# A change to a kernel

A Trainium2 kernel in raw Bass. Each change is traced through the code before it is run; then its result is given, and at the end why.

## The inputs

The reference program's inputs, by name, type and shape:

~~~text
x: float32 [384, 1024]
src: int32 [6528]
dst: int32 [6528]
edge_type_5: int32 [6528]
L0_gnn_edge_type_weights: float32 [4]
L0_gnn_wq: float32 [1024, 1024]
L0_gnn_bq: float32 [1024]
L0_gnn_wk: float32 [1024, 1024]
L0_gnn_bk: float32 [1024]
L0_gnn_wv: float32 [1024, 1024]
L0_gnn_bv: float32 [1024]
L0_gnn_wiq: float32 [1024, 1024]
L0_gnn_biq: float32 [1024]
L0_gnn_wik: float32 [1024, 1024]
L0_gnn_bik: float32 [1024]
L0_gnn_wiv: float32 [1024, 1024]
L0_gnn_biv: float32 [1024]
L0_gnn_wo: float32 [1024, 1024]
L0_gnn_bo: float32 [1024]
~~~

## The kernel

This version passes the check below. Parts that the changes do not touch are left out, as marked.

~~~python
from contextlib import ExitStack
import numpy as np
import concourse.bass as bass
from concourse import mybir
F32 = mybir.dt.float32
F32R = mybir.dt.float32r
F16 = mybir.dt.float16
BF16 = mybir.dt.bfloat16
I32 = mybir.dt.int32
ALU = mybir.AluOpType
ACT = mybir.ActivationFunctionType
P = 128
N = 384
F = 1024
H = 16
D = F // H
NT = N // P
KT = F // P
PAIRS = H // 2
E = 6528
ET = E // P
EG = 4
GROUPS = -(-ET // EG)
DST_ROW = 64
NW = 3 + 3 + 1
SLABS = NW * KT
HALF = 512
GS = F // HALF
KS = KT // GS
RAW = 3
RING = 4
AHEAD = RING - 1
EPS = 1e-5
LOW = -3.0e38
SCALE = 1.0 / float(np.sqrt(D))
UNWRITTEN = -1.0
assert SCALE == 0.125 and H * D == F and ET * P == E
V0, VV0, Q0, K0, QK0, O0 = 0, KT, 2 * KT, 3 * KT, 4 * KT, 6 * KT
BQ, BK, BV, BIQ, BIK, BIV = (n * KT for n in range(6))
WARM = [18, 4, 3]
TILES_AHEAD = 3
UNITS_FROM = 2
CHAIN = (NT + ET) // 2
LATE = CHAIN - NT
UNIT_ORDER = [6, 0, 7, 1, 8, 2, 9, 3, 10, 4, 11, 5, 12]
assert 2 * CHAIN == NT + ET and LATE == 6 * EG and sorted(UNIT_ORDER) == list(range(GROUPS))
LO_ALL = QK0 + TILES_AHEAD + 3
def tiles_of(group):
    return range(group * EG, min((group + 1) * EG, ET))
def gat_kernel(nc, slabs, x, edge_cols, edge_rows, edge_weights, biases, bo, out):
    with ExitStack() as ctx:
        def sb(name, shape, dt):
            return ctx.enter_context(nc.sbuf_tensor(name, shape, dt))
        def sem(name):
            return ctx.enter_context(nc.semaphore(name))
        x_sb = sb("x_sb", [P, NT, F], F32)
        a_hi = sb("a_hi", [P, KT, N], F32R)
        a_lo = sb("a_lo", [P, KT, N], F32R)
# ... lines 59 to 63 left out
        raw = sb("raw", [P, RAW, F], F32)
        w_hi = sb("w_hi", [P, RING, F], F32R)
# ... lines 66 to 70 left out
        work = sb("work", [P, NT * N + N], F32)
        prob = sb("prob", [P, 3, NT, N], F32)
        pt_hi = sb("pt_hi", [P, NT, N], F32R)
        pt_lo = sb("pt_lo", [P, NT, N], F32R)
        work2 = sb("work2", [P, NT * N + N], F32)
        bias = sb("bias", [P, 6 * KT], F32)
        cols_i = sb("cols_i", [P, 3, ET], I32)
        cols = sb("cols", [P, 2, ET], F32)
        rows_i = sb("rows_i", [ET, 2, P], I32)
        rows = sb("rows", [ET, 2, P], F32)
        key_row = sb("key_row", [ET, P], F32)
        key = sb("key", [P, ET], F32)
        later = sb("later", [P, ET], F32)
        junk = sb("junk", [P, 2, P], BF16)
        key_dump = sb("key_dump", [P, ET], F32)
        live = sb("live", [P, ET], F32)
        cell = sb("cell", [P, ET], I32)
        dump = sb("dump", [P, ET], F32)
        self_cell = sb("self_cell", [P, NT], I32)
# ... lines 90 to 95 left out
        ident = sb("ident", [P, P], F32)
# ... lines 97 to 99 left out
        mean_var = sb("mean_var", [P, NT, 2], F32)
        var_eps = sb("var_eps", [P, NT], F32)
        minus_half = sb("minus_half", [P, NT], F32)
        rstd = sb("rstd", [P, NT], F32)
        shift = sb("shift", [P, NT], F32)
# ... lines 105 to 116 left out
        cells = [nc.dram_tensor(f"cells{c}", (N * N + P, 1), F32) for c in range(2)]
        key_rows = nc.dram_tensor("key_rows", (1, E), F32)
        def key_copy(pos):
            first, n = [(work2, 0), (work2, 4), (work2, 8), (work, 0), (work, 4), (work, 8), (prob, 19), (prob, 23),
                        (prob, 3), (prob, 7), (prob, 11), (prob, 15), (prob, 0)][pos], len(tiles_of(UNIT_ORDER[pos])) * P
            flat = prob[:, :, :, :].rearrange("p a t n -> p (a t n)") if first[0] is prob else first[0]
            return flat[:, first[1] * P:first[1] * P + n]
        def cell_rows(c):
            return cells[c][0:N * N, :].rearrange("(t p n) a -> p t (n a)", p=P, n=N)
        bank = [ctx.enter_context(nc.psum_tensor(f"bank{i}", [P, HALF], F32)) for i in range(8)]
        h_bank = [bank[5], bank[4], bank[7], bank[6], bank[0], bank[1], bank[2], bank[5]]
        tile_bank = bank[3:5]
        v2_bank = [bank[5:8], bank[0:3]]
        pair_bank = bank[3]
        head_bank = bank[4]
        cut = HALF + HALF // 2
        out_pieces = [(0, n, slice(0, HALF), bank[b][:, :]) for n, b in enumerate((3, 2, 5))]
        out_pieces += [(1, n, slice(HALF, F), bank[b][:, :]) for n, b in enumerate((6, 0))]
        out_pieces += [(1, 2, slice(HALF, cut), bank[1][:, 0:cut - HALF]), (1, 2, slice(cut, F), bank[7][:, 0:F - cut])]
        edges_in, rows_in, small_in, y_in = sem("edges_in"), sem("rows_in"), sem("small_in"), sem("y_in")
        ew_in = sem("ew_in")
        x_in = [[sem(f"x_in{t}_{b}") for b in range(2)] for t in range(NT)]
        slab_in = [sem(f"slab_in{r}") for r in range(RAW)]
        const_step, iota_ok, above_ok = sem("const_step"), sem("iota_ok"), sem("above_ok")
        dump_ok, ident_ok, fill_ok = sem("dump_ok"), sem("ident_ok"), sem("fill_ok")
        edge_step, rows_ok, key_row_ok, keys_out, later_ok, value_ok = (
            sem("edge_step"), sem("rows_ok"), sem("key_row_ok"), sem("keys_out"), sem("later_ok"), sem("value_ok"))
        keys_in = [sem(f"keys_in{i}") for i in range(GROUPS)]
        value_step, live_ok, cell_ok = sem("value_step"), sem("live_ok"), sem("cell_ok")
        filled = sem("filled")
        scattered = [sem(f"scattered{c}") for c in range(2)]
        mask_in = sem("mask_in")
        sp_step, sp_in, sp_exp, sp_ln, sp_ok = sem("sp_step"), sem("sp_in"), sem("sp_exp"), sem("sp_ln"), sem("sp_ok")
        mask_step, mask_ok = sem("mask_step"), sem("mask_ok")
        stats_step, stats_agg, var_ok, rstd_ok, shift_ok, h_ok = (
            sem("stats_step"), sem("stats_agg"), sem("var_ok"), sem("rstd_ok"), sem("shift_ok"), sem("h_ok"))
        h_step, h_last_ok = sem("h_step"), sem("h_last_ok")
        h_turned, h_hi, h_lo = sem("h_turned"), sem("h_hi"), sem("h_lo")
        half_hi, half_lo, early_hi = sem("half_hi"), sem("half_lo"), sem("early_hi")
        slab_hi, slab_lo, slab_lo_dve, slab_used = sem("slab_hi"), sem("slab_lo"), sem("slab_lo_dve"), sem("slab_used")
        tile_hi, tile_lo = sem("tile_hi"), sem("tile_lo")
        v2_done, v2_hi, v2_lo = sem("v2_done"), sem("v2_hi"), sem("v2_lo")
        score_done, masked = sem("score_done"), sem("masked")
        exp_done, inv_ok, prob_ok = sem("exp_done"), sem("inv_ok"), sem("prob_ok")
        pt_done, pt_hi_ok, pt_lo_ok = sem("pt_done"), sem("pt_hi_ok"), sem("pt_lo_ok")
        head_done, half_ok, head_sum, head_hi, head_lo = (
            sem("head_done"), sem("half_ok"), sem("head_sum"), sem("head_hi"), sem("head_lo"))
        y_ok, out_done, out_ok, stored = sem("y_ok"), sem("out_done"), sem("out_ok"), sem("stored")
        def score_bank(c):
            return bank[(0, 1, 7, 2, 5, 6)[c]]
        def pt_bank(h, m):
            return bank[((0, 1, 7), (2, 5, 6))[h % 2 if h < H - 4 else 0][m]]
        block = ctx.enter_context(nc.Block())
        def tile_place(t):
            stage, j = t // KT, t % KT
            if stage < 3:
                hi, lo, b = [(b_hi, b_lo, BV), (b_hi, b_lo, BQ), (c_hi, c_lo, BK)][stage]
                return hi[:, j, :], lo[:, j, :], b + j, tile_bank[t % 2]
            pair = (t - 3 * KT) // 2
            hi, lo, b = [(q2_hi, q2_lo, BIQ), (k2_hi, k2_lo, BIK)][t % 2]
            return hi[:, pair % 2, :], lo[:, pair % 2, :], b + pair, bank[4] if t - 3 * KT in (1, 3) else pair_bank
        def split_place(s):
            j = s - O0 - KS
            if j < 0:
                return w_hi[:, s % RING, :], w_lo[:, s % RING, :]
            hi, lo = (b_hi, b_lo) if j < 3 else (c_hi, c_lo)
            part = slice(j % 3 * F, (j % 3 + 1) * F)
            return tuple(a[:, :, :].rearrange("p k n -> p (k n)")[:, part] for a in (hi, lo))
        def wait_split_place(eng, s):
            if s >= O0 + KS:
                eng.wait_ge(slab_used, O0)
            elif s >= RING:
                eng.wait_ge(slab_used, s - RING + 1)
        def lo_by_vector(s):
            return 2 <= s < LO_ALL
        def lo_count(s):
            return sum(lo_by_vector(r) == lo_by_vector(s) for r in range(s + 1))
        def wait_lo(eng, s):
            eng.wait_ge(slab_lo_dve if lo_by_vector(s) else slab_lo, lo_count(s))
        def slabs_of_step(j):
            return [range(38 + 2 * j, 39 + 2 * j), range(39 + 2 * j, 40 + 2 * j)] if j < PAIRS - 2 else [
                range(50 + 3 * (j - 6), 51 + 3 * (j - 6)), range(51 + 3 * (j - 6), 53 + 3 * (j - 6))]
        def chunk_at(j, n, x):
            return 6 * j + 2 * n + x
        def slab_of(t):
            return t if t < KT else t + KT
        def rows_of(h):
            own = (h % 2) * D
            return slice(own, own + D), slice(D - own, 2 * D - own)
# ... lines 206 to 208 left out
        def _(sp_eng):
            for t in range(NT):
                sp_eng.dma_start(x_sb[:, t, 0:HALF], x[t * P:(t + 1) * P, 0:HALF]).then_inc(x_in[t][0], 16)
            def load_keys(pos):
                unit = UNIT_ORDER[pos]
                part = key_rows[0:1, unit * EG * P:(unit * EG + len(tiles_of(unit))) * P]
                sp_eng.dma_start(key_copy(pos), part.to_broadcast([P, len(tiles_of(unit)) * P])).then_inc(
                    keys_in[pos], 16)
            for s in range(SLABS):
# ... lines 218 to 224 left out
                if s == 1:
# ... lines 226 to 228 left out
                    for i in range(2):
                        sp_eng.dma_start(rows_i[:, i, :], edge_rows[i * DST_ROW:i * DST_ROW + ET, :]).then_inc(rows_in, 16)
                    sp_eng.dma_start(cols_i[:], edge_cols).then_inc(edges_in, 16)
                if s == 2:
# ... lines 233 to 235 left out
                if s == 3:
                    sp_eng.wait_ge(key_row_ok, 1)
                    sp_eng.dma_start(key_rows[0, :].rearrange("(t e) -> t e", e=P), key_row[:]).then_inc(keys_out, 16)
                if 4 <= s < 4 + GROUPS:
                    if s == 4:
                        sp_eng.wait_ge(keys_out, 16)
                    elif s == 10:
                        sp_eng.wait_ge(filled, 32)
                    load_keys(s - 4)
                if s == Q0 + 2:
                    sp_eng.wait_ge(h_turned, KT)
                    sp_eng.wait_ge(later_ok, 3 * EG)
                    for t in range(NT):
                        sp_eng.dma_start(y[:, t, :], x[t * P:(t + 1) * P, :]).then_inc(y_in, 16)
# ... lines 250 to 255 left out
        def _(pool):
            nc.gpsimd.iota(iota[:], pattern=[[1, N]], base=0, channel_multiplier=0,
                           allow_small_or_imprecise_dtypes=True).then_inc(iota_ok, 1)
            nc.gpsimd.memset(above[:], 1.0).then_inc(const_step, 1)
            nc.gpsimd.memset(ident[:], 0.0).then_inc(const_step, 1)
            nc.gpsimd.memset(minus_half[:], -0.5).then_inc(const_step, 1)
            nc.gpsimd.iota(dump[:], pattern=[[0, ET]], base=N * N, channel_multiplier=1,
                           allow_small_or_imprecise_dtypes=True).then_inc(dump_ok, 1)
            for t in range(NT):
                nc.gpsimd.iota(self_cell[:, t:t + 1], pattern=[[0, 1]], base=t * P * (N + 1),
                               channel_multiplier=N + 1).then_inc(dump_ok, 1)
            pool.wait_ge(const_step, 3)
            nc.gpsimd.affine_select(out=above[:], in_=above[:], compare_op=ALU.is_gt, fill=0.0,
                                    base=0, pattern=[[1, P]], channel_multiplier=-1).then_inc(above_ok, 1)
            nc.gpsimd.affine_select(out=ident[:], in_=ident[:], compare_op=ALU.not_equal, fill=1.0,
                                    base=0, pattern=[[-1, P]], channel_multiplier=1).then_inc(ident_ok, 1)
            for c in range(2):
                nc.gpsimd.memset(prob[:, c], (LOW, UNWRITTEN)[c]).then_inc(fill_ok, 1)
            for t in range(NT):
                pool.wait_ge(var_ok, t + 1)
                nc.gpsimd.tensor_tensor(rstd[:, t:t + 1], var_eps[:, t:t + 1], minus_half[:, 0:1],
                                        ALU.pow).then_inc(rstd_ok, 1)
            def split_lo(s):
                pool.wait_ge(slab_hi, s)
                hi, lo = split_place(s)
                nc.gpsimd.tensor_tensor(lo, raw[:, s % RAW, :], hi.bitcast(F32), ALU.subtract).then_inc(slab_lo, 1)
            def pair_lo_part(pair):
                pool.wait_ge(head_hi, pair + 1)
                nc.gpsimd.tensor_tensor(a_lo[:, pair, :], head_out, a_hi[:, pair, :].bitcast(F32),
                                        ALU.subtract).then_inc(head_lo, 1)
            for b in range(2):
                half = slice(b * HALF, (b + 1) * HALF)
                pool.wait_ge((half_hi, early_hi)[b], 1)
                nc.gpsimd.tensor_tensor(w_lo[:, 0, half], raw[:, 0, half], w_hi[:, 0, half].bitcast(F32),
                                        ALU.subtract).then_inc((half_lo, slab_lo)[b], 1)
            def scatter(i, c):
                if i == 0:
                    pool.wait_ge(filled, 32)
                    pool.wait_ge(sp_ok, 1)
                    pool.wait_ge(dump_ok, 1 + NT)
                else:
                    pool.wait_ge(scattered[c], 16 * i)
                if c == 0 and i < NT:
                    nc.gpsimd.indirect_dma_start(
                        out=cells[0][:, :], out_offset=bass.IndirectOffsetOnAxis(ap=self_cell[:, i:i + 1], axis=0),
                        in_=sp[:, 1, 3:4], in_offset=None).then_inc(scattered[0], 16)
                    return
                t = i - NT if c == 0 else LATE + i
                pool.wait_ge(value_ok, 1)
                pool.wait_ge(cell_ok, UNIT_ORDER.index(t // EG) + 1)
                nc.gpsimd.indirect_dma_start(
                    out=cells[c][:, :], out_offset=bass.IndirectOffsetOnAxis(ap=cell[:, t:t + 1], axis=0),
                    in_=value[:, t:t + 1], in_offset=None).then_inc(scattered[c], 16)
            split_lo(1)
            pool.wait_ge(rows_in, 32)
            nc.gpsimd.tensor_copy(rows[:], rows_i[:]).then_inc(rows_ok, 1)
            pool.wait_ge(rows_ok, 1)
            nc.gpsimd.tensor_scalar(key_row[:], rows[:, 0, :], float(N), 0.0, ALU.mult, ALU.add).then_inc(rows_ok, 1)
            pool.wait_ge(rows_ok, 2)
            nc.gpsimd.tensor_tensor(key_row[:], key_row[:], rows[:, 1, :], ALU.add).then_inc(key_row_ok, 1)
            done = 0
            while done < 2 * CHAIN:
                scatter(done // 2, done % 2)
                done += 1
            for c in range(2):
                pool.wait_ge(scattered[c], 16 * CHAIN)
                pool.dma_start((mask, mask_late)[c], cell_rows(c)).then_inc(mask_in, 16)
            def norm_part(j, n):
                for x in range(2):
                    c = 2 * n + x
                    pool.wait_ge(inv_ok, chunk_at(j, n, x) + 1)
                    nc.gpsimd.tensor_scalar(probs[j % 2][x][:, n, :], probs[j % 2][x][:, n, :],
                                            row_inv[:, j % 2, c:c + 1], 1.0, ALU.mult, ALU.mult).then_inc(prob_ok, 1)
            for j in range(PAIRS):
                first, second = slabs_of_step(j)
# ... lines 331 to 340 left out
        def _(act):
            def split_hi(s):
                act.wait_ge(slab_in[s % RAW], 16 * (s // RAW + 1))
                wait_split_place(act, s)
                nc.scalar.activation(split_place(s)[0], raw[:, s % RAW, :], ACT.Copy).then_inc(slab_hi, 1)
            def tile_hi_part(t):
                hi, _, b, psum = tile_place(t)
                act.wait_ge(slab_used, slab_of(t) + 1)
                nc.scalar.activation(hi, psum[:, 0:N], ACT.Identity, bias=bias[:, b:b + 1]).then_inc(tile_hi, 1)
            def first_slab_hi():
                half = slice(0, HALF)
                act.wait_ge(slab_in[0], 16)
                nc.scalar.activation(w_hi[:, 0, half], raw[:, 0, half], ACT.Copy).then_inc(half_hi, 1)
            for t in range(NT):
                act.dma_start(x_sb[:, t, HALF:F], x[t * P:(t + 1) * P, HALF:F]).then_inc(x_in[t][1], 16)
            for t in range(NT):
                if t == NT - 1:
                    first_slab_hi()
                if t < NT - 1:
                    act.wait_ge(shift_ok, t + 1)
                    nc.scalar.activation(x_sb[:, t, :], x_sb[:, t, :], ACT.Relu, scale=rstd[:, t:t + 1],
                                         bias=shift[:, t:t + 1]).then_inc(h_ok, 1)
                else:
                    act.wait_ge(h_step, 1)
                    act.wait_ge(rstd_ok, NT)
                    for part in (slice(0, HALF // 2), slice(HALF // 2, HALF)):
                        nc.scalar.activation(x_sb[:, t, part], x_sb[:, t, part], ACT.Copy,
                                             scale=rstd[:, t:t + 1]).then_inc(h_ok, 1)
            for k in range(KT):
                act.wait_ge(h_turned, k + 1)
                nc.scalar.activation(a_hi[:, k, :], h_bank[k][:, 0:N], ACT.Copy).then_inc(h_hi, 1)
                if k == KT // 2:
                    split_hi(1)
            for s in range(2, AHEAD):
                split_hi(s)
            act.wait_ge(sp_in, 1)
            nc.scalar.activation(sp[:, 2, :], sp[:, 1, :], ACT.Exp).then_inc(sp_exp, 1)
            act.wait_ge(small_in, 16)
            for s in range(QK0 + TILES_AHEAD):
                if s < 2:
                    tile_hi_part(s)
# ... lines 382 to 391 left out
                elif s < Q0:
                    g, k = (s - VV0) // KS, (s - VV0) % KS
                    if k == KS - 1:
                        for t in range(NT):
# ... lines 396 to 400 left out
                            nc.scalar.activation(
                                v2[:, t, g * pairs:(g + 1) * pairs, 0:4:3, :],
                                v2_bank[g][t][:, :].rearrange("p (a b d) -> p a b d", b=2, d=D),
                                ACT.Copy).then_inc(v2_hi, 1)
                else:
                    tile_hi_part(s - KT)
            def pair_hi_part(pair):
                act.wait_ge(head_sum, 2 * pair + 2)
                nc.scalar.activation(a_hi[:, pair, :], head_out, ACT.Copy).then_inc(head_hi, 1)
            def exp_part(j, n):
                for x in range(2):
                    c = 2 * n + x
                    act.wait_ge(masked, chunk_at(j, n, x) + 1)
                    nc.scalar.activation(probs[j % 2][x][:, n, :], probs[j % 2][x][:, n, :], ACT.Exp, scale=-1.0,
                                         bias=neg_max[:, j % 2, c:c + 1],
                                         accum_out=row_sum[:, j % 2, c:c + 1]).then_inc(exp_done, 1)
            def pt_hi_part(h, m):
                act.wait_ge(pt_done, h * NT + m + 1)
                nc.scalar.activation(pt_hi[:, m, :], pt_bank(h, m)[:, 0:N], ACT.Copy).then_inc(pt_hi_ok, 1)
            def half_part(h):
                own, other = rows_of(h)
                act.wait_ge(head_done, h + 1)
                b = BIV + h // 2
                nc.scalar.activation(half_sum[own, :], head_bank[other, 0:N], ACT.Identity,
                                     bias=bias[own, b:b + 1]).then_inc(half_ok, 1)
# ... lines 426 to 456 left out
        def _(dve):
            def edge_keys():
                dve.wait_ge(edges_in, 16)
                nc.vector.tensor_copy(cols[:], cols_i[:, 0:2, :]).then_inc(edge_step, 1)
                nc.vector.tensor_scalar(type3[:], cols_i[:, 2, :], 3, None, ALU.add).then_inc(edge_step, 1)
                dve.wait_ge(edge_step, 2)
                nc.vector.scalar_tensor_tensor(key[:], cols[:, 0, :], float(N), cols[:, 1, :],
                                               op0=ALU.mult, op1=ALU.add).then_inc(edge_step, 1)
                nc.vector.tensor_scalar(cls_e[:], type3[:], 3, None, ALU.bitwise_and).then_inc(edge_step, 1)
                dve.wait_ge(dump_ok, 1)
                dve.wait_ge(edge_step, 4)
                nc.vector.tensor_tensor(key_dump[:], key[:], dump[:], ALU.subtract).then_inc(edge_step, 1)
            def edge_sign():
                dve.wait_ge(ew_in, 16)
                nc.vector.tensor_scalar(sp[:, 0, :], ew[:], -1.0, None, ALU.mult).then_inc(sp_step, 1)
                nc.vector.tensor_scalar(sp[:, 4, :], ew[:], 0.0, None, ALU.max).then_inc(sp_step, 1)
                dve.wait_ge(sp_step, 1)
                nc.vector.tensor_tensor(sp[:, 1, :], sp[:, 0, :], ew[:], ALU.min).then_inc(sp_in, 1)
            def shift_part(t):
                dve.wait_ge(rstd_ok, t + 1)
                nc.vector.scalar_tensor_tensor(shift[:, t:t + 1], mean_var[:, t, 0:1], -1.0, rstd[:, t:t + 1],
                                               op0=ALU.mult, op1=ALU.mult).then_inc(shift_ok, 1)
            def edge_unit_later(pos):
                tiles = tiles_of(UNIT_ORDER[pos])
                dve.wait_ge(keys_in[pos], 16)
                dve.wait_ge(above_ok, 1)
                for i, t in enumerate(tiles):
                    turn = pos * EG + i
                    if turn >= 2:
                        dve.wait_ge(later_ok, turn - 1)
                    nc.vector.scalar_tensor_tensor(
                        junk[:, turn % 2, :], key_copy(pos)[:, i * P:(i + 1) * P], key[:, t:t + 1], above[:],
                        op0=ALU.is_equal, op1=ALU.mult, accum_out=later[:, t:t + 1]).then_inc(later_ok, 1)
            def edge_unit_cells(pos):
                tiles = tiles_of(UNIT_ORDER[pos])
                a, b = tiles[0], tiles[-1] + 1
                dve.wait_ge(later_ok, min(pos * EG + EG, ET))
                nc.vector.scalar_tensor_tensor(live[:, a:b], later[:, a:b], 0.0, key_dump[:, a:b],
                                               op0=ALU.is_equal, op1=ALU.mult).then_inc(live_ok, 1)
                dve.wait_ge(live_ok, pos + 1)
                nc.vector.tensor_tensor(cell[:, a:b], live[:, a:b], dump[:, a:b], ALU.add).then_inc(cell_ok, 1)
            def edge_unit(pos):
                edge_unit_later(pos)
                edge_unit_cells(pos)
            def edge_values():
                dve.wait_ge(sp_ln, 1)
                dve.wait_ge(sp_step, 2)
                nc.vector.tensor_tensor(sp[:, 0, :], sp[:, 3, :], sp[:, 4, :], ALU.add).then_inc(sp_step, 1)
                dve.wait_ge(sp_step, 3)
                nc.vector.tensor_scalar(sp[:, 1, :], sp[:, 0, :], 1.0 / SCALE, None, ALU.mult).then_inc(sp_ok, 1)
                dve.wait_ge(sp_ok, 1)
                nc.vector.tensor_scalar(value_part[:, 0, :], cls_e[:], 0.0, sp[:, 1, 0:1], ALU.is_equal,
                                        ALU.mult).then_inc(value_step, 1)
                for c in range(1, 4):
                    last, into = value_part[:, (c - 1) % 2, :], value if c == 3 else value_part[:, c % 2, :]
                    dve.wait_ge(value_step, 2 * c - 1)
                    nc.vector.tensor_scalar(live[:], cls_e[:], float(c), sp[:, 1, c:c + 1], ALU.is_equal,
                                            ALU.mult).then_inc(value_step, 1)
                    dve.wait_ge(value_step, 2 * c)
                    nc.vector.tensor_tensor(into[:, :], live[:], last, ALU.add).then_inc(
                        value_step if c < 3 else value_ok, 1)
                dve.wait_ge(value_ok, 1)
            for t in range(NT):
                for b in range(2):
                    dve.wait_ge(x_in[t][b], 16)
                    nc.vector.bn_stats(stats[:, t, b, :], x_sb[:, t, b * HALF:(b + 1) * HALF]).then_inc(stats_step, 1)
                    if t >= 1 and b == 0:
                        shift_part(t - 1)
                dve.wait_ge(stats_step, 2 * (t + 1))
                nc.vector.bn_aggr(mean_var[:, t, :], stats[:, t, :, :]).then_inc(stats_agg, 1)
                dve.wait_ge(stats_agg, t + 1)
                nc.vector.tensor_scalar(var_eps[:, t:t + 1], mean_var[:, t, 1:2], EPS, None, ALU.add).then_inc(var_ok, 1)
            for b in range(2):
                h_last = x_sb[:, NT - 1, b * HALF:(b + 1) * HALF]
                nc.vector.tensor_scalar(h_last, h_last, mean_var[:, NT - 1, 0:1], 0.0, ALU.subtract,
                                        ALU.max).then_inc(h_step, 1)
            dve.wait_ge(rstd_ok, NT)
            dve.wait_ge(h_step, 2)
            nc.vector.tensor_scalar(h_last, h_last, rstd[:, NT - 1:NT], None, ALU.mult).then_inc(h_last_ok, 1)
            dve.wait_ge(slab_in[0], 16)
            nc.vector.tensor_copy(w_hi[:, 0, HALF:F], raw[:, 0, HALF:F]).then_inc(early_hi, 1)
            def tile_lo_part(t):
                hi, lo, b, psum = tile_place(t)
                dve.wait_ge(tile_hi, t + 1)
                nc.vector.scalar_tensor_tensor(lo, psum[:, 0:N], bias[:, b:b + 1], hi.bitcast(F32),
                                               op0=ALU.add, op1=ALU.subtract).then_inc(tile_lo, 1)
            def pair_lo_part(pair):
                dve.wait_ge(head_hi, pair + 1)
                nc.vector.tensor_tensor(a_lo[:, pair, :], head_out, a_hi[:, pair, :].bitcast(F32),
                                        ALU.subtract).then_inc(head_lo, 1)
            def split_lo(s):
                dve.wait_ge(slab_hi, s)
                hi, lo = split_place(s)
                nc.vector.tensor_tensor(lo, raw[:, s % RAW, :], hi.bitcast(F32), ALU.subtract).then_inc(slab_lo_dve, 1)
            def build_mask():
                dve.wait_ge(mask_in, 32)
                nc.vector.scalar_tensor_tensor(mask_part, mask_late, 0.0, mask, op0=ALU.is_lt,
                                               op1=ALU.mult).then_inc(mask_step, 1)
                dve.wait_ge(mask_step, 1)
                nc.vector.scalar_tensor_tensor(mask, mask_late, 0.0, mask_part, op0=ALU.max,
                                               op1=ALU.add).then_inc(mask_ok, 1)
            for k in range(KT):
                dve.wait_ge(h_hi, k + 1)
                nc.vector.tensor_tensor(a_lo[:, k, :], h_bank[k][:, 0:N], a_hi[:, k, :].bitcast(F32),
                                        ALU.subtract).then_inc(h_lo, 1)
            edge_sign()
            for s in range(2, AHEAD):
                split_lo(s)
            for s in range(QK0 + TILES_AHEAD):
                if s < 2:
                    tile_lo_part(s)
                if lo_by_vector(s + AHEAD):
                    split_lo(s + AHEAD)
                if s < VV0:
                    if s >= 2:
# ... lines 572 to 592 left out
            def max_part(j, n):
                for x in range(2):
                    c, at = 2 * n + x, chunk_at(j, n, x)
                    dve.wait_ge(score_done, at + 1)
                    if at == 0:
                        dve.wait_ge(mask_ok, 1)
                    if at == 6:
                        dve.wait_ge(y_ok, NT)
                    nc.vector.tensor_tensor_reduce(
                        out=probs[j % 2][x][:, n, :], in0=score_bank(c)[:, 0:N], in1=mask[:, n, :], scale=-SCALE,
                        scalar=3.4e38, op0=ALU.add, op1=ALU.min,
                        accum_out=neg_max[:, j % 2, c:c + 1]).then_inc(masked, 1)
            def inv_part(j, n):
                for x in range(2):
                    c = 2 * n + x
                    dve.wait_ge(exp_done, chunk_at(j, n, x) + 1)
                    nc.vector.reciprocal(row_inv[:, j % 2, c:c + 1], row_sum[:, j % 2, c:c + 1]).then_inc(inv_ok, 1)
            def pt_lo_part(h, m):
                dve.wait_ge(pt_hi_ok, h * NT + m + 1)
                nc.vector.tensor_tensor(pt_lo[:, m, :], pt_bank(h, m)[:, 0:N], pt_hi[:, m, :].bitcast(F32),
                                        ALU.subtract).then_inc(pt_lo_ok, 1)
            def head_part(h):
                own, _ = rows_of(h)
                dve.wait_ge(half_ok, h + 1)
                if h >= 2:
                    dve.wait_ge(head_lo, h // 2)
                nc.vector.tensor_tensor(head_out[own, :], head_bank[own, 0:N], half_sum[own, :],
                                        ALU.add).then_inc(head_sum, 1)
            def y_part(t):
                dve.wait_ge(y_in, 16 * (NT + 1))
                nc.vector.tensor_tensor(y[:, t, :], y[:, t, :], bo_sb, ALU.add).then_inc(y_ok, 1)
# ... lines 624 to 659 left out
            for i, (_, n, cols_out, psum) in enumerate(out_pieces):
                dve.wait_ge(out_done, i + 1)
                nc.vector.tensor_tensor(y[:, n, cols_out], psum, y[:, n, cols_out], ALU.add).then_inc(out_ok, 1)
        @block.tensor
        def _(pe):
            def products(psum, w, a, first, last):
                nc.tensor.matmul(psum, w[0], a[0], start=first, stop=False)
                nc.tensor.matmul(psum, w[1], a[0], start=False, stop=False)
                return nc.tensor.matmul(psum, w[0], a[1], start=False, stop=last)
            def split_slab(s):
                wait_lo(pe, s)
                return split_place(s)
            def tile(t, a_h, a_l, ks=range(KT)):
                hi, lo = split_slab(slab_of(t))
                if t > 3 * KT + 4:
                    pe.wait_ge(tile_lo, t)
                elif t >= 2:
                    pe.wait_ge(tile_lo, t - 1)
                psum = tile_place(t)[3]
                for k in ks:
# ... lines 680 to 682 left out
                if k == KT - 1:
                    mm.then_inc(slab_used, 1)
            def moving(s, base, a_h, a_l, banks, done):
                hi, lo = split_slab(s)
                g, part = (s - base) // KS, (s - base) % KS
                for n in range(NT):
# ... lines 689 to 692 left out
                                      k == 0, k == KT - 1)
                    if n == NT - 1:
                        mm.then_inc(slab_used, 1)
                    elif part == KS - 1:
                        mm.then_inc(done, 1)
            def warm(n):
                for _ in range(n):
                    nc.tensor.matmul(tile_bank[0][:, 0:N], above[:], iota[:], start=True, stop=True)
            def turn_h(k, t):
                mm = nc.tensor.transpose(h_bank[k][:, t * P:(t + 1) * P], x_sb[:, t, k * P:(k + 1) * P], ident[:])
                if t == NT - 1:
                    mm.then_inc(h_turned, 1)
            pe.wait_ge(iota_ok, 1)
            pe.wait_ge(above_ok, 1)
            warm(WARM[0])
            pe.wait_ge(ident_ok, 1)
            for t in range(NT - 1):
                pe.wait_ge(h_ok, t + 1)
                for k in range(KT - 1):
                    turn_h(k, t)
                warm(WARM[t + 1])
            for b in range(2):
                pe.wait_ge(h_ok, NT + b)
                for k in range(2 * b, 2 * b + 2):
                    turn_h(k, NT - 1)
            def first_tile():
                hi, lo = split_place(0)
                psum = tile_place(0)[3]
                pe.wait_ge(half_lo, 1)
                for k in range(KT):
                    c = slice(k * P, (k + 1) * P)
                    if k == KT // 2:
                        wait_lo(pe, 0)
                    pe.wait_ge(h_hi, k + 1)
                    nc.tensor.matmul(psum[:, 0:N], hi[:, c], a_hi[:, k, :], start=(k == 0), stop=False)
                    nc.tensor.matmul(psum[:, 0:N], lo[:, c], a_hi[:, k, :], start=False, stop=False)
                    if k == 0:
                        pe.wait_ge(h_last_ok, 1)
                        for late in range(KT // 2, KT - 1):
                            turn_h(late, NT - 1)
                    pe.wait_ge(h_lo, k + 1)
                    mm = nc.tensor.matmul(psum[:, 0:N], hi[:, c], a_lo[:, k, :], start=False, stop=(k == KT - 1))
                    if k == 0:
                        for t in range(NT):
                            turn_h(KT - 1, t)
                mm.then_inc(slab_used, 1)
            first_tile()
            for t in range(KT):
                if t >= 1:
                    tile(t, a_hi, a_lo)
            for s in range(VV0, Q0):
                if s - VV0 < KS:
                    pe.wait_ge(tile_lo, (s - VV0 + 1) * GS)
                moving(s, VV0, b_hi, b_lo, v2_bank, v2_done)
            for t in range(KT, 3 * KT):
                tile(t, a_hi, a_lo)
            def pair_tile(t, ks=range(KT)):
                if t % 2 == 0:
                    tile(t, b_hi, b_lo, ks)
                else:
                    tile(t, c_hi, c_lo, ks)
            def scores(j, n):
                turn, m = j % 2, slice(n * P, (n + 1) * P)
                if n == 0:
                    pe.wait_ge(tile_lo, 3 * KT + 2 * j + 2)
                    if j >= 1:
                        pe.wait_ge(masked, chunk_at(j - 1, NT - 1, 1) + 1)
                for p, (q, k) in enumerate(((q2_hi, k2_hi), (q2_hi, k2_lo), (q2_lo, k2_hi))):
                    for x in range(2):
# ... lines 762 to 764 left out
                        if p == 2:
                            mm.then_inc(score_done, 1)
            def turn_probs(h):
                pe.wait_ge(prob_ok, chunk_at(h // 2, NT - 1, h % 2) + 1)
                j, turn = h // 2 + 1, h % 2 if h < H - 4 else 0
                for m in range(NT):
                    if j < PAIRS:
                        pe.wait_ge(masked, chunk_at(j, (turn * NT + m) // 2, (turn * NT + m) % 2) + 1)
                    for n in range(NT):
                        mm = nc.tensor.transpose(pt_bank(h, m)[:, n * P:(n + 1) * P],
                                                 probs[h // 2 % 2][h % 2][:, n, m * P:(m + 1) * P], ident[:])
                    mm.then_inc(pt_done, 1)
            def heads_values(h):
                pair = h // 2
                if h >= 1:
                    pe.wait_ge(head_sum, h)
                else:
                    pe.wait_ge(tile_lo, 3 * KT + 4)
                for m in range(NT):
                    pe.wait_ge(pt_lo_ok, h * NT + m + 1)
                    w = v2[:, m, pair, 2 * (h % 2):2 * (h % 2) + 2, :]
                    nc.tensor.matmul(head_bank[:, 0:N], w, pt_hi[:, m, :], start=(m == 0), stop=False)
                    mm = nc.tensor.matmul(head_bank[:, 0:N], w, pt_lo[:, m, :], start=False, stop=(m == NT - 1))
                mm.then_inc(head_done, 1)
# ... lines 789 to 855 left out
def kernel(x, src, dst, edge_type_5, L0_gnn_edge_type_weights, L0_gnn_wq, L0_gnn_bq, L0_gnn_wk, L0_gnn_bk,
# ... lines 857 to 860 left out
    def stay(w):
        return np.asarray(w).reshape(KT, P, KT, P).transpose(0, 3, 2, 1).reshape(KT, P, F)
    def move(w):
        return np.asarray(w).reshape(GS, HALF, KS, GS, P).transpose(0, 2, 4, 3, 1).reshape(KT, P, F)
# ... lines 865 to 868 left out
    rows = np.zeros((P, P), edges[0].dtype)
# ... lines 870 to 879 left out
    args = [nc.dram_tensor(name, a.shape, mybir.dt.from_np(a.dtype), kind="ExternalInput").ap()
            for name, a in arrays.items()]
    out = nc.dram_tensor("out_y", (N, F), F32, kind="ExternalOutput").ap()
# ... lines 883 to 885 left out
~~~

## The check

Each version is built for the chip and then run in the instruction-level simulator with its race detector on. The run must end, and the outputs must be finite and agree with the reference within bounds. A version can fail by a data race, a semaphore race, a deadlock, NaN or inf, wrong values, a read of memory that it has not written, or a refusal by the build. The simulator fills memory that was never written with NaN and refuses most reads of bytes that still belong to an earlier tile. The race detector takes semaphore waits and drains, with what follows from them, as order. Queue order serves between TensorE's matmuls and transposes, except in the row-tile case below; on another engine it does not order a compute instruction's write after an earlier compute instruction's read, whatever the distance. It also counts as data races, when nothing orders them, two engines on one PSUM bank and 32-partition quadrant, reads included; two matmuls from different row tiles of one tiling mode into one bank and quadrant; and two Pool instructions in which different Q7 cores both read or both write the same 16 partitions, the cores being counted from each operand's start partition. A wait on an engine's compute instruction covers its earlier compute instructions. Most reads of SBUF or PSUM bytes last written under another tensor's name are refused, padding included.

## Change 1, to the kernel above

~~~diff
--- before.py
+++ after.py
@@ -77,7 +77,6 @@
         cols_i = sb("cols_i", [P, 3, ET], I32)
         cols = sb("cols", [P, 2, ET], F32)
         rows_i = sb("rows_i", [ET, 2, P], I32)
-        rows = sb("rows", [ET, 2, P], F32)
         key_row = sb("key_row", [ET, P], F32)
         key = sb("key", [P, ET], F32)
         later = sb("later", [P, ET], F32)
@@ -123,8 +122,11 @@
             return flat[:, first[1] * P:first[1] * P + n]
         def cell_rows(c):
             return cells[c][0:N * N, :].rearrange("(t p n) a -> p t (n a)", p=P, n=N)
-        bank = [ctx.enter_context(nc.psum_tensor(f"bank{i}", [P, HALF], F32)) for i in range(8)]
-        h_bank = [bank[5], bank[4], bank[7], bank[6], bank[0], bank[1], bank[2], bank[5]]
+        bank_low = ctx.enter_context(nc.psum_tensor("bank_low", [P, NT, HALF], F32))
+        bank = [bank_low[:, i, :] for i in range(NT)]
+        bank += [ctx.enter_context(nc.psum_tensor(f"bank{i}", [P, HALF], F32)) for i in range(NT, 8)]
+        slack = slice(N, HALF)
+        h_bank = [bank[5], bank[4], bank[7], bank[6], bank[0], bank[1], bank[2]]
         tile_bank = bank[3:5]
         v2_bank = [bank[5:8], bank[0:3]]
         pair_bank = bank[3]
@@ -139,8 +141,8 @@
         slab_in = [sem(f"slab_in{r}") for r in range(RAW)]
         const_step, iota_ok, above_ok = sem("const_step"), sem("iota_ok"), sem("above_ok")
         dump_ok, ident_ok, fill_ok = sem("dump_ok"), sem("ident_ok"), sem("fill_ok")
-        edge_step, rows_ok, key_row_ok, keys_out, later_ok, value_ok = (
-            sem("edge_step"), sem("rows_ok"), sem("key_row_ok"), sem("keys_out"), sem("later_ok"), sem("value_ok"))
+        edge_step, key_row_ok, keys_out, later_ok, value_ok = (
+            sem("edge_step"), sem("key_row_ok"), sem("keys_out"), sem("later_ok"), sem("value_ok"))
         keys_in = [sem(f"keys_in{i}") for i in range(GROUPS)]
         value_step, live_ok, cell_ok = sem("value_step"), sem("live_ok"), sem("cell_ok")
         filled = sem("filled")
@@ -150,7 +152,7 @@
         mask_step, mask_ok = sem("mask_step"), sem("mask_ok")
         stats_step, stats_agg, var_ok, rstd_ok, shift_ok, h_ok = (
             sem("stats_step"), sem("stats_agg"), sem("var_ok"), sem("rstd_ok"), sem("shift_ok"), sem("h_ok"))
-        h_step, h_last_ok = sem("h_step"), sem("h_last_ok")
+        var_last_ok, h_step, h_last_ok = sem("var_last_ok"), sem("h_step"), sem("h_last_ok")
         h_turned, h_hi, h_lo = sem("h_turned"), sem("h_hi"), sem("h_lo")
         half_hi, half_lo, early_hi = sem("half_hi"), sem("half_lo"), sem("early_hi")
         slab_hi, slab_lo, slab_lo_dve, slab_used = sem("slab_hi"), sem("slab_lo"), sem("slab_lo_dve"), sem("slab_used")
@@ -167,6 +169,10 @@
         def pt_bank(h, m):
             return bank[((0, 1, 7), (2, 5, 6))[h % 2 if h < H - 4 else 0][m]]
         block = ctx.enter_context(nc.Block())
+        def turned_h(k):
+            return h_bank[k][:, 0:N] if k < KT - 1 else bank_low[:, :, slack]
+        def h_columns(a, k):
+            return a[:, k, :] if k < KT - 1 else a[:, k, :].rearrange("p (t n) -> p t n", n=P)
         def tile_place(t):
             stage, j = t // KT, t % KT
             if stage < 3:
@@ -272,9 +278,20 @@
             for c in range(2):
                 nc.gpsimd.memset(prob[:, c], (LOW, UNWRITTEN)[c]).then_inc(fill_ok, 1)
             for t in range(NT):
-                pool.wait_ge(var_ok, t + 1)
+                if t < NT - 1:
+                    pool.wait_ge(stats_agg, t + 1)
+                    nc.gpsimd.tensor_scalar(var_eps[:, t:t + 1], mean_var[:, t, 1:2], EPS, 0.0, ALU.add,
+                                            ALU.add).then_inc(var_ok, 1)
+                if t < NT - 1:
+                    pool.wait_ge(var_ok, t + 1)
+                else:
+                    pool.wait_ge(var_last_ok, 1)
                 nc.gpsimd.tensor_tensor(rstd[:, t:t + 1], var_eps[:, t:t + 1], minus_half[:, 0:1],
                                         ALU.pow).then_inc(rstd_ok, 1)
+                if t < NT - 1:
+                    pool.wait_ge(rstd_ok, t + 1)
+                    nc.gpsimd.tensor_scalar(shift[:, t:t + 1], mean_var[:, t, 0:1], rstd[:, t:t + 1], -1.0, ALU.mult,
+                                            ALU.mult).then_inc(shift_ok, 1)
             def split_lo(s):
                 pool.wait_ge(slab_hi, s)
                 hi, lo = split_place(s)
@@ -283,6 +300,7 @@
                 pool.wait_ge(head_hi, pair + 1)
                 nc.gpsimd.tensor_tensor(a_lo[:, pair, :], head_out, a_hi[:, pair, :].bitcast(F32),
                                         ALU.subtract).then_inc(head_lo, 1)
+            pool.wait_ge(h_last_ok, 2)
             for b in range(2):
                 half = slice(b * HALF, (b + 1) * HALF)
                 pool.wait_ge((half_hi, early_hi)[b], 1)
@@ -307,12 +325,6 @@
                     out=cells[c][:, :], out_offset=bass.IndirectOffsetOnAxis(ap=cell[:, t:t + 1], axis=0),
                     in_=value[:, t:t + 1], in_offset=None).then_inc(scattered[c], 16)
             split_lo(1)
-            pool.wait_ge(rows_in, 32)
-            nc.gpsimd.tensor_copy(rows[:], rows_i[:]).then_inc(rows_ok, 1)
-            pool.wait_ge(rows_ok, 1)
-            nc.gpsimd.tensor_scalar(key_row[:], rows[:, 0, :], float(N), 0.0, ALU.mult, ALU.add).then_inc(rows_ok, 1)
-            pool.wait_ge(rows_ok, 2)
-            nc.gpsimd.tensor_tensor(key_row[:], key_row[:], rows[:, 1, :], ALU.add).then_inc(key_row_ok, 1)
             done = 0
             while done < 2 * CHAIN:
                 scatter(done // 2, done % 2)
@@ -363,13 +375,13 @@
                 else:
                     act.wait_ge(h_step, 1)
                     act.wait_ge(rstd_ok, NT)
-                    for part in (slice(0, HALF // 2), slice(HALF // 2, HALF)):
-                        nc.scalar.activation(x_sb[:, t, part], x_sb[:, t, part], ACT.Copy,
-                                             scale=rstd[:, t:t + 1]).then_inc(h_ok, 1)
+                    part = slice(0, HALF // 2)
+                    nc.scalar.activation(x_sb[:, t, part], x_sb[:, t, part], ACT.Copy,
+                                         scale=rstd[:, t:t + 1]).then_inc(h_ok, 1)
             for k in range(KT):
                 act.wait_ge(h_turned, k + 1)
-                nc.scalar.activation(a_hi[:, k, :], h_bank[k][:, 0:N], ACT.Copy).then_inc(h_hi, 1)
-                if k == KT // 2:
+                nc.scalar.activation(h_columns(a_hi, k), turned_h(k), ACT.Copy).then_inc(h_hi, 1)
+                if k == KT // 2 - 1:
                     split_hi(1)
             for s in range(2, AHEAD):
                 split_hi(s)
@@ -472,10 +484,6 @@
                 nc.vector.tensor_scalar(sp[:, 4, :], ew[:], 0.0, None, ALU.max).then_inc(sp_step, 1)
                 dve.wait_ge(sp_step, 1)
                 nc.vector.tensor_tensor(sp[:, 1, :], sp[:, 0, :], ew[:], ALU.min).then_inc(sp_in, 1)
-            def shift_part(t):
-                dve.wait_ge(rstd_ok, t + 1)
-                nc.vector.scalar_tensor_tensor(shift[:, t:t + 1], mean_var[:, t, 0:1], -1.0, rstd[:, t:t + 1],
-                                               op0=ALU.mult, op1=ALU.mult).then_inc(shift_ok, 1)
             def edge_unit_later(pos):
                 tiles = tiles_of(UNIT_ORDER[pos])
                 dve.wait_ge(keys_in[pos], 16)
@@ -520,21 +528,20 @@
                 for b in range(2):
                     dve.wait_ge(x_in[t][b], 16)
                     nc.vector.bn_stats(stats[:, t, b, :], x_sb[:, t, b * HALF:(b + 1) * HALF]).then_inc(stats_step, 1)
-                    if t >= 1 and b == 0:
-                        shift_part(t - 1)
                 dve.wait_ge(stats_step, 2 * (t + 1))
                 nc.vector.bn_aggr(mean_var[:, t, :], stats[:, t, :, :]).then_inc(stats_agg, 1)
-                dve.wait_ge(stats_agg, t + 1)
-                nc.vector.tensor_scalar(var_eps[:, t:t + 1], mean_var[:, t, 1:2], EPS, None, ALU.add).then_inc(var_ok, 1)
+                if t == NT - 1:
+                    dve.wait_ge(stats_agg, NT)
+                    nc.vector.tensor_scalar(var_eps[:, t:t + 1], mean_var[:, t, 1:2], EPS, None, ALU.add).then_inc(var_last_ok, 1)
             for b in range(2):
                 h_last = x_sb[:, NT - 1, b * HALF:(b + 1) * HALF]
                 nc.vector.tensor_scalar(h_last, h_last, mean_var[:, NT - 1, 0:1], 0.0, ALU.subtract,
                                         ALU.max).then_inc(h_step, 1)
             dve.wait_ge(rstd_ok, NT)
             dve.wait_ge(h_step, 2)
-            nc.vector.tensor_scalar(h_last, h_last, rstd[:, NT - 1:NT], None, ALU.mult).then_inc(h_last_ok, 1)
-            dve.wait_ge(slab_in[0], 16)
-            nc.vector.tensor_copy(w_hi[:, 0, HALF:F], raw[:, 0, HALF:F]).then_inc(early_hi, 1)
+            for part in (slice(HALF // 2, HALF), slice(HALF, F)):
+                h_last = x_sb[:, NT - 1, part]
+                nc.vector.tensor_scalar(h_last, h_last, rstd[:, NT - 1:NT], None, ALU.mult).then_inc(h_last_ok, 1)
             def tile_lo_part(t):
                 hi, lo, b, psum = tile_place(t)
                 dve.wait_ge(tile_hi, t + 1)
@@ -557,8 +564,15 @@
                                                op1=ALU.add).then_inc(mask_ok, 1)
             for k in range(KT):
                 dve.wait_ge(h_hi, k + 1)
-                nc.vector.tensor_tensor(a_lo[:, k, :], h_bank[k][:, 0:N], a_hi[:, k, :].bitcast(F32),
+                nc.vector.tensor_tensor(h_columns(a_lo, k), turned_h(k), h_columns(a_hi, k).bitcast(F32),
                                         ALU.subtract).then_inc(h_lo, 1)
+                if k == 0:
+                    dve.wait_ge(slab_in[0], 16)
+                    nc.vector.tensor_copy(w_hi[:, 0, HALF:F], raw[:, 0, HALF:F]).then_inc(early_hi, 1)
+                if k == KT // 2:
+                    dve.wait_ge(rows_in, 32)
+                    nc.vector.scalar_tensor_tensor(key_row[:], rows_i[:, 0, :], float(N), rows_i[:, 1, :],
+                                                   op0=ALU.mult, op1=ALU.add).then_inc(key_row_ok, 1)
             edge_sign()
             for s in range(2, AHEAD):
                 split_lo(s)
@@ -699,7 +713,8 @@
                 for _ in range(n):
                     nc.tensor.matmul(tile_bank[0][:, 0:N], above[:], iota[:], start=True, stop=True)
             def turn_h(k, t):
-                mm = nc.tensor.transpose(h_bank[k][:, t * P:(t + 1) * P], x_sb[:, t, k * P:(k + 1) * P], ident[:])
+                place = h_bank[k][:, t * P:(t + 1) * P] if k < KT - 1 else bank[t][:, slack]
+                mm = nc.tensor.transpose(place, x_sb[:, t, k * P:(k + 1) * P], ident[:])
                 if t == NT - 1:
                     mm.then_inc(h_turned, 1)
             pe.wait_ge(iota_ok, 1)
@@ -708,33 +723,38 @@
             pe.wait_ge(ident_ok, 1)
             for t in range(NT - 1):
                 pe.wait_ge(h_ok, t + 1)
-                for k in range(KT - 1):
+                for k in range(KT):
                     turn_h(k, t)
                 warm(WARM[t + 1])
-            for b in range(2):
-                pe.wait_ge(h_ok, NT + b)
-                for k in range(2 * b, 2 * b + 2):
-                    turn_h(k, NT - 1)
+            pe.wait_ge(h_ok, NT)
+            for k in range(2):
+                turn_h(k, NT - 1)
+            pe.wait_ge(h_last_ok, 1)
+            for k in range(2, KT // 2):
+                turn_h(k, NT - 1)
             def first_tile():
                 hi, lo = split_place(0)
-                psum = tile_place(0)[3]
-                pe.wait_ge(half_lo, 1)
+                psum = tile_place(0)[3][:, 0:N]
+                def product(w, a, k, last=False):
+                    return nc.tensor.matmul(psum, w[:, k * P:(k + 1) * P], a[:, k, :], start=(k == 0 and w is hi and a is a_hi),
+                                            stop=last)
                 for k in range(KT):
-                    c = slice(k * P, (k + 1) * P)
                     if k == KT // 2:
                         wait_lo(pe, 0)
                     pe.wait_ge(h_hi, k + 1)
-                    nc.tensor.matmul(psum[:, 0:N], hi[:, c], a_hi[:, k, :], start=(k == 0), stop=False)
-                    nc.tensor.matmul(psum[:, 0:N], lo[:, c], a_hi[:, k, :], start=False, stop=False)
+                    product(hi, a_hi, k)
+                    if k >= 2:
+                        product(lo, a_hi, k)
                     if k == 0:
-                        pe.wait_ge(h_last_ok, 1)
-                        for late in range(KT // 2, KT - 1):
+                        pe.wait_ge(h_last_ok, 2)
+                        for late in range(KT // 2, KT):
                             turn_h(late, NT - 1)
                     pe.wait_ge(h_lo, k + 1)
-                    mm = nc.tensor.matmul(psum[:, 0:N], hi[:, c], a_lo[:, k, :], start=False, stop=(k == KT - 1))
-                    if k == 0:
-                        for t in range(NT):
-                            turn_h(KT - 1, t)
+                    mm = product(hi, a_lo, k, k == KT - 1)
+                    if k == 1:
+                        pe.wait_ge(half_lo, 1)
+                        for early in range(2):
+                            product(lo, a_hi, early)
                 mm.then_inc(slab_used, 1)
             first_tile()
             for t in range(KT):
~~~

### Trace

1. The hunks in order.
- `rows` and `rows_ok` are removed, and `var_last_ok` is added.
- Banks 0 to 2 become views of `bank_low` [P, 3, 512]; `slack` is columns 384:512; `h_bank` loses its eighth entry.
- `turned_h` and `h_columns` give [P, 3, 128] views for k = 7.
- Pool computes `var_eps` and `shift` for t = 0, 1 and gains `pool.wait_ge(h_last_ok, 2)`; its `key_row` block goes.
- ScalarE scales only columns 0:256 of tile 2, and `split_hi(1)` moves to k = 3.
- VectorE loses `shift_part`, scales 256:512 and 512:1024, and issues the `w_hi` second-half copy at k = 0 and `key_row` at k = 4.
- TensorE turns k = 7 into `bank[t][:, slack]`; `first_tile` is reordered and the `half_lo` wait moves to k = 1.

2. PSUM space: three banks plus five is eight. `bank_low` rows are 512 fp32, so each view is one bank. `v2_bank[g][t][:, :]` slices a view and stays legal.

3. Statistics chain. For t = 0, 1, Pool waits `stats_agg >= t + 1`, writes `var_eps`, waits `var_ok`, writes `rstd`, waits `rstd_ok`, then writes `shift`. All operands start at partition 0, so each core keeps its partitions. `var_ok` and `shift_ok` now have Pool as their only incrementer. For t = 2, `dve.wait_ge(stats_agg, NT)` precedes the `var_eps` write and the two `h_step` operations that read `mean_var`. `minus_half` is covered by `pool.wait_ge(const_step, 3)`. The chain is ordered.

4. Tile 2 of `x_sb`. ScalarE writes 0:256 after `h_step >= 1`, taking `h_ok` to 3. VectorE writes 256:512 and 512:1024 after `h_step >= 2` and `rstd_ok >= 3`, taking `h_last_ok` to 1, then 2. The ranges are disjoint. TensorE reads k = 0, 1 after `h_ok >= 3`, k = 2, 3 after `h_last_ok >= 1`, and k = 4 to 7 after `h_last_ok >= 2`. Each read has its wait. A printed wait for `h_ok >= 4` no longer exists; left-out lines are not judged.

5. Slack columns and bank collisions. Banks 0, 1, 2 hold k = 4, 5, 6 in 0:384 and k = 7 in 384:512. The Trainium skill, "PSUM — Partial Sum Buffer", says two engines on one bank and quadrant collide even at disjoint columns. `h_turned` counts k = 0 to 7 in order: 1 to 4 before `first_tile`, 5 to 8 in the `late` loop. That loop writes bank 0 (k = 4), bank 1 (k = 5), bank 2 (k = 6), then `bank[2][:, slack]` (k = 7, t = 2). ScalarE reads `turned_h(6)`, bank 2, after `act.wait_ge(h_turned, 7)`. The k = 7 transpose into bank 2 is the eighth increment. Does anything order ScalarE's k = 6 read after it? ScalarE's earlier waits are `h_turned` up to 7 and, in `split_hi(1)`, `slab_in[1]`, with no `wait_split_place` wait since 1 < RING. The slab load waits are left out, but slab 1 fills a fresh `raw` slot. In the other direction, TensorE issues the k = 7 transpose having waited only `h_hi >= 1`. Neither access is ordered against the other: a bank 2 collision between TensorE and ScalarE.

6. A second pair in the same banks. ScalarE at k = 7 reads `bank_low[:, :, slack]`, banks 0, 1 and 2, after only `h_turned >= 8`. VectorE reads banks 0, 1, 2 at k = 4, 5, 6 after `h_hi >= k + 1`. ScalarE never waits on `h_lo` in this loop, and VectorE's k = 4, 5, 6 reads wait only for `h_hi` 5, 6, 7, not 8. The check counts reads against reads, so this pair is also unordered. In the earlier version bank 5 was reused only after `pe.wait_ge(h_lo, 1)`, which passed order on through `h_turned`.

7. `first_tile` and `w_hi`. The first matmul, `product(hi, a_hi, 0)`, reads `w_hi[:, 0, 0:128]`. ScalarE writes it in `first_slab_hi`, which is issued before the activation that brings `h_ok` to 3. A wait on an engine's compute instruction covers its earlier compute instructions, so `pe.wait_ge(h_ok, NT)` orders it. The `lo` columns 0:512 are first read at k = 1 after `half_lo >= 1`. Columns 512:1024 of `hi` and `lo` are read from k = 4 after `wait_lo(pe, 0)`, which is `slab_lo >= 1`; Pool's increment follows `early_hi`. These reads are closed.

8. Accumulation. `start` is true only for k = 0 with `hi` and `a_hi`, the first matmul into bank 3. The count is 8 hi·hi, 8 hi·lo, and lo·hi for k = 2 to 7 plus `early` 0, 1, which gives 24 products. `stop` lands on the last, k = 7. The transposes between go to banks 0 to 2 and leave bank 3's bits alone. The sum is complete.

9. Deadlock. VectorE k = 0 needs `h_hi >= 1`, then `slab_in[0]`. Pool needs `h_last_ok >= 2`, `half_hi`, then `early_hi`; all come without TensorE progress past k = 0. `key_row` at k = 4 needs `h_hi >= 5`, which needs `h_turned >= 5`, reached after `h_hi >= 1` and `h_last_ok >= 2`. The sync queue at s = 3 waits `key_row_ok`; slabs 0 and 1 and `rows_i` are issued earlier in the printed order. No cycle appears in the printed lines.

10. The `key_row` instruction. Both inputs are int32 slices of `rows_i` starting at partition 0, after `rows_in >= 32`. VectorE converts integers to fp32, and keys stay below 384 · 384 = 147456, under 2^24, so they are exact. Its single increment matches `sp_eng.wait_ge(key_row_ok, 1)`.

11. Written bytes under k = 7. The slack of banks 0 and 1 is written in the `range(KT)` loops for t = 0, 1, and bank 2 in the `late` loop, all under `bank_low`, all covered by `h_turned >= 8`. The column order t·128 + n matches `h_columns`. The values would be right.

12. Weighing. The build should accept the operands, the counts agree, and the waits can be met. The unordered PSUM pairs of steps 5 and 6 remain, and both lack an ordering on every schedule. The first met is ScalarE's read of `turned_h(6)` against the transpose into `bank[2][:, slack]`; the second is ScalarE's three-bank read at k = 7 against VectorE's reads of banks 0 to 2. The forecast is a data race reported as a PSUM bank conflict on `bank_low`.

Verdict before the run: it fails with a data race (chance of passing: 6 in 100).

### Result

The version failed with a data race.

~~~text
PsumBankConflict: PSUM bank conflict (core 0): Activation READ(bank_low) and the earlier PE WRITE(bank_low) both use PSUM bank 2, partitions 0-31, and nothing orders them: the earlier instruction is PE instruction #50 and engine Activation is only synchronized with PE instructions through #49.
Prior Instruction I-2101 :  PE Matmult out=[dt.float32@bank_low_set+1408:[[1536, 128], [1, 128]]] in=[dt.float32@ident_set:[[128, 128], [1, 128]], dt.float32@x_sb_set+2944:[[3072, 128], [1, 128]]] start_tensor_calc=True stop_tensor_calc=True is_transpose=True tile_size=(128, 128) tile_position=(0, 0)  update:S[h_turned]++1
Current Instruction I-750 : ACT Activation wait:S[h_turned]>=7 out=[dt.float32r@a_hi_set+2304:[[3072, 128], [1, 384]]] in=[dt.float32@bank_low_set+1024:[[1536, 128], [1, 384]], 0, 1, 0] func=ActivationFunctionType.Copy  update:S[h_hi]++1
~~~

## Trying a fix

Step 5 found it: Activation I-750 reads `bank_low` bank 2 (k = 6) on `h_turned` >= 7, while PE I-2101, instruction #50, is the eighth increment. That read needs count 8. Step 6's pair needs `h_lo` >= 7 before ScalarE's three-bank read.

~~~diff
--- before.py
+++ after.py
@@ -380,5 +380,7 @@
                                          scale=rstd[:, t:t + 1]).then_inc(h_ok, 1)
             for k in range(KT):
-                act.wait_ge(h_turned, k + 1)
+                act.wait_ge(h_turned, k + 1 if k < KT - 2 else KT)
+                if k == KT - 1:
+                    act.wait_ge(h_lo, KT - 1)
                 nc.scalar.activation(h_columns(a_hi, k), turned_h(k), ACT.Copy).then_inc(h_hi, 1)
                 if k == KT // 2 - 1:
~~~

The k = 6 read then follows both transposes into bank 2, and VectorE inherits that order through `h_hi`. At k = 7, VectorE's reads of banks 0 to 2 are finished. TensorE reaches the eighth `h_turned` with only `h_hi` >= 1 and `h_last_ok` >= 2, and VectorE reaches `h_lo` 7 with `h_hi` 7, so neither wait closes a cycle. The remaining risk is a fault in left-out lines that the first one hid. Chance of passing: 87 in 100.

The patched version passed the check.

The run confirms the patch as a whole (not run on a chip): it cures the fault and keeps the slack layout. No message showed step 6's pair, and no run tested the `h_lo` wait alone. The patch gives up ScalarE's k = 6 copy beside the last transpose, and its k = 7 copy beside VectorE's subtraction from bank 2. The forecast's "with only `h_hi` >= 1 and `h_last_ok` >= 2" is false: TensorE also waited for `iota_ok`, `above_ok`, `ident_ok` and `h_ok` >= 3. Its "both transposes into bank 2" is false too: four transposes write that bank, k = 6 for t = 0 to 2 and k = 7 for t = 2, and count 8 covers all of them.

## Why change 1 failed

The rule is in the Trainium skill, "PSUM — Partial Sum Buffer": two engines that access one bank and quadrant at the same time collide even at disjoint columns, reads included. Before the change, banks 0 to 2 held one k each, and the k = 7 transposes into bank 5 followed `h_lo >= 1`. The skill measured a status error and wrong data for colliding readers, so a chip would risk both where the accesses overlap (not run).

The trace in hindsight. Step 5 decided it. One phrase there is false: "having waited only `h_hi >= 1`". TensorE had also waited `h_last_ok >= 2` just before the `late` loop; that count comes from VectorE's scaling of tile 2 and follows none of ScalarE's k = 6 copy. Its list of ScalarE's earlier waits is also short: it omits `shift_ok`, `slab_in[0]`, `h_step` and `rstd_ok`, none of which follows the k = 7 transpose into bank 2. Step 5 guessed that the left-out load of slab 1 adds no order; the message settles it.

Steps 4 and 9 rested on left-out lines; the patched version keeps the edits they examined, and its run ended without a deadlock. The pair in step 6 holds by the printed lines, but no run showed it alone.

Step 8 is false in calling `product(hi, a_hi, 0)` the first matmul into bank 3: `warm` writes `tile_bank[0]`, which is `bank[3]`, before it. It is the first matmul of its accumulation group, and its `start` clears the bits that `warm` left.

To carry over. When a change packs a new TensorE output into unused columns of a PSUM bank, list every read and write of that bank by another engine in the same quadrants. Check that waits or drains, with what follows from them, order each one against the new write, and that accesses by different engines are ordered against each other. Disjoint columns within one bank and quadrant give no protection.
